# A change to a kernel

A Trainium2 kernel in raw Bass. Each change is traced through the code before it is run; then its result is given, and at the end why.

## The inputs

From the reference program:

~~~python
kernel_name = 'mk_adaln_d2_jaxref_r4_631f07'
~~~

The reference program's inputs, by name, type and shape:

~~~text
L0_attn_X: float32 [2, 2048, 256]
L0_attn_W_q: float32 [512, 256]
L0_attn_W_k: float32 [512, 256]
L0_attn_W_v: float32 [512, 256]
L0_attn_W_o: float32 [256, 512]
L0_attn_lambda_q1: float32 [16, 16]
L0_attn_lambda_k1: float32 [16, 16]
L0_attn_lambda_q2: float32 [16, 16]
L0_attn_lambda_k2: float32 [16, 16]
L0_attn_rms_scale: float32 [32]
L0_ffn_wg: float32 [256, 8]
L0_ffn_w1: float32 [8, 256, 512]
L0_ffn_w3: float32 [8, 256, 512]
L0_ffn_w2: float32 [8, 512, 256]
L0_c: float32 [2, 256]
L0_wmod: float32 [256, 1536]
L1_attn_wq: float32 [256, 256]
L1_attn_bq: float32 [256]
L1_attn_wk: float32 [256, 256]
L1_attn_bk: float32 [256]
L1_attn_wv: float32 [256, 256]
L1_attn_bv: float32 [256]
L1_attn_wo: float32 [256, 256]
L1_attn_bo: float32 [256]
L1_ffn_wg: float32 [256, 8]
L1_ffn_w1: float32 [8, 256, 1024]
L1_ffn_w2: float32 [8, 1024, 256]
L1_c: float32 [2, 256]
L1_wmod: float32 [256, 1536]
~~~

## The kernel

This version passes the check below. Parts that the changes do not touch are left out, as marked.

~~~python
from contextlib import ExitStack
import concourse.bass as bass
from concourse import mybir
F32 = mybir.dt.float32
BF16 = mybir.dt.bfloat16
I32 = mybir.dt.int32
ALU = mybir.AluOpType
ACT = mybir.ActivationFunctionType
AX = mybir.AxisListType
ds = bass.ds
P = 128
B, N, D = 2, 2048, 256
# ... lines 13 to 15 left out
GROUP = 512
GT = GROUP // P
# ... lines 18 to 20 left out
DH = 16
# ... lines 22 to 31 left out
for _name, _width in (("ident", P), ("ones", P), ("before", P), ("upto", P), ("mask_q", P), ("mask_k", P),
# ... lines 33 to 37 left out
def constants(np):
# ... lines 39 to 45 left out
    put("before", p < m)
    put("upto", p <= m)
    put("mask_q", np.where(m > p, -BIG, 0.0))
    put("mask_k", np.where(p > m, -BIG, 0.0))
    put("iota", m)
    put("part", p)
    put("headof", p // DH == np.arange(NE)[None, :])
    put("blockdiag", np.repeat(p // DH == np.arange(NE)[None, :], 17, axis=1))
    put("tile_of", np.repeat(np.arange(T), NE)[None, :])
    put("expert", np.arange(NE)[None, :])
    put("expert_base", np.arange(NE)[None, :] * CAP1)
    return c
def wait_apart(engine, sem, value, passed):
    engine.wait_ge(sem, value)
    engine.sem_inc(passed, 1)
class Counted:
    def __init__(self, engine, sem, base=0):
        self.engine, self.sem, self.base, self.n = engine, sem, base, 0
    def then(self, instruction):
        self.n += 1
        instruction.then_inc(self.sem, 1)
        self.engine.wait_ge(self.sem, self.base + self.n)
    def then_apart(self, instruction, passed):
        self.n += 1
        instruction.then_inc(self.sem, 1)
        wait_apart(self.engine, self.sem, self.base + self.n, passed)
class Core:
    def __init__(self, nc, ctx):
        self.nc, self.ctx = nc, ctx
        sb = self.sb
# ... lines 76 to 81 stand in the diff
        self.passed = ctx.enter_context(nc.semaphore("passed"))
    def sb(self, name, shape, dtype):
        return self.ctx.enter_context(self.nc.sbuf_tensor(name, shape, dtype))
    def c(self, name):
        a, b = CONSTS[name]
        return self.consts[:, a:b]
GATE_A, SHIFT_B, SCALE_B, GATE_B = range(4)
class stage(ExitStack):
    def __init__(self, nc, name):
        super().__init__()
        self.nc, self.name, self.sems = nc, name, []
    def sb(self, n, shape, dtype):
        return self.enter_context(self.nc.sbuf_tensor(f"{self.name}_{n}", shape, dtype))
    def ps(self, n, shape, dtype=F32):
        return self.enter_context(self.nc.psum_tensor(f"{self.name}_{n}", shape, dtype))
    def sem(self, n):
        self.sems.append(self.enter_context(self.nc.semaphore(f"{self.name}_{n}")))
        return self.sems[-1]
    def engines(self):
        self.callback(self.clear)
        return self.enter_context(self.nc.Block())
    def clear(self):
        with self.nc.Block() as block:
            @block.gpsimd
# ... lines 106 to 108 left out
def setup(nc, core, X, consts, cT, wmod):
    with stage(nc, "setup") as s:
# ... lines 111 to 115 left out
        sign = s.sb("gate_sign", [P, D], F32)
        gate = s.sb("gate_abs", [P, D], F32)
        ps_row = [s.ps(f"ps_row{i}", [P, GROUP]) for i in range(4)]
        ps_pre = s.ps("ps_pre", [P, 2, 2 * DC, B])
        x_in, small_in, w_in, c_exp, steps, silu_ok, row_ok, row_used, pre_ok = (
            s.sem(n) for n in ("x_in", "small_in", "w_in", "c_exp_ok", "setup_steps", "silu_ok", "row_ok",
                               "row_used", "pre_ok"))
        block = s.engines()
        units = [(layer, b, half) for layer in range(2) for b in range(B) for half in range(2)]
        @block.sync
        def _(sp):
            for layer in range(2):
                sp.dma_start(c[:, layer], cT[layer].rearrange("(k p) b -> p k b", p=P)).then_inc(small_in, 16)
            sp.dma_start(core.consts[:], consts).then_inc(small_in, 16)
            for layer in range(2):
                sp.dma_start(w[:, layer], wmod[layer].rearrange("(k p) n -> p k n", p=P)).then_inc(w_in, 16)
            sp.dma_start(core.x[:], X.rearrange("b (t p) d -> p (b t) d", p=P)).then_inc(x_in, 16)
            sp.wait_ge(x_in, 16)
        @block.scalar
        def _(act):
            act.wait_ge(small_in, 48)
            act.activation(e[:], c[:], ACT.Exp, scale=-1.0).then_inc(c_exp, 1)
        @block.vector
        def _(dve):
# ... lines 140 to 145 stand in the diff
            link(dve.reciprocal(e[:], e[:]))
            link(dve.tensor_tensor(silu[:], c[:], e[:], ALU.mult))
            flat = silu[:].rearrange("p l k b -> p (l k b)")
            dve.tensor_copy(wide[:].rearrange("p l k b m -> p (l k b) m"),
                            flat.unsqueeze(2).broadcast_to([P, 2 * DC * B, P])).then_inc(silu_ok, 1)
            dve.wait_ge(pre_ok, 1)
            dve.tensor_copy(core.pre[:, :, 0:DC], ps_pre[:, :, 0:DC])
            dve.tensor_scalar(core.pre[:, :, DC:], ps_pre[:, :, DC:], 1.0, None, ALU.add)
            for n, (layer, b, half) in enumerate(units):
                dve.wait_ge(row_ok, n + 1)
                psum, row = ps_row[n % 4], core.rows[:, layer, b]
                at = 0 if half == 0 else D
                link(dve.tensor_scalar(sign[:], psum[:, at:at + D], 0.0, 2.0, ALU.is_ge, ALU.mult))
                link(dve.tensor_scalar(sign[:], sign[:], -1.0, None, ALU.add))
                link(dve.tensor_tensor(gate[:], psum[:, at:at + D], sign[:], ALU.mult))
                link(dve.tensor_scalar(gate[:], gate[:], 0.25, None, ALU.max))
                link(dve.tensor_tensor(row[:, GATE_A if half == 0 else GATE_B], gate[:], sign[:], ALU.mult))
                if half == 0:
                    last = dve.tensor_copy(row[:, SHIFT_B], psum[:, D:2 * D])
                else:
                    last = dve.tensor_scalar(row[:, SCALE_B], psum[:, 0:D], 1.0, None, ALU.add)
                last.then_inc(row_used, 1)
        @block.tensor
        def _(pe):
# ... lines 170 to 185 left out
def norm_statistics(dve, chain, core, g, mv, stats, rstd, var_ok, std_ok):
    for j in range(GT):
        last = dve.bn_stats(stats[:, j], core.x[:, ds(g * GT + j, 1), :])
    chain.then_apart(last, core.passed)
    for j in range(GT):
        last = dve.bn_aggr(mv[:, j], stats[:, j])
# ... lines 192 to 200 left out
        last = dve.tensor_scalar(normed[:, j:j + 1, :], core.x[:, ds(g * GT + j, 1), :], mv[:, j, 0:1],
                                 rstd[:, j:j + 1], ALU.subtract, ALU.mult)
# ... lines 203 to 206 left out
        last = (b + 1) * NG - 1
# ... lines 208 to 210 left out
def project0(nc, core, wT, qk_parts, v_rows):
    with stage(nc, "project0") as s:
# ... lines 213 to 218 left out
        SLOTS = 4
        parts = s.sb("parts", [P, SLOTS, 3, GROUP], BF16)
        rest = s.sb("rest", [P, SLOTS, GROUP], F32)
# ... lines 222 to 236 left out
        def _(sp):
# ... lines 238 to 243 left out
            for b in range(B):
                with sp.Fori(b * NG, (b + 1) * NG) as g:
                    at = sp.snap((g - b * NG) * GROUP)
                    for o in range(QK):
                        which, head = o // 4, b * H + (o % 4) * 4
                        wait_apart(sp, parts_ok, g * QK + o + 1 + SLOTS, core.passed)
                        sp.dma_start(qk_parts[:, which, head:head + 4, :, ds(at, GROUP)].rearrange(
                            "s n d t -> (n d) s t"), parts[:, o % SLOTS]).then_inc(stored[o % SLOTS], 16)
                    wait_apart(sp, out_used, (g + 2) * GT, core.passed)
# ... lines 253 to 258 left out
        def _(act):
# ... lines 260 to 262 left out
            def step(b, g, next_b, after):
# ... lines 264 to 268 left out
                for o in range(QK + 1):
# ... lines 270 to 273 left out
                    if o > 0:
                        slot = (o - 1) % SLOTS
                        act.wait_ge(rest_ok, g * QK + o + 2)
                        act.activation(parts[:, slot, 1], rest[:, slot], ACT.Copy).then_inc(mid_ok, 1)
# ... lines 278 to 282 left out
        def _(pool):
            pool.sem_inc(parts_ok, SLOTS)
            def step(b, g, next_b, after):
                for o in range(QK):
                    pool.wait_ge(mid_ok, g * QK + o + 1)
                    pool.tensor_tensor(parts[:, o % SLOTS, 2], rest[:, o % SLOTS], parts[:, o % SLOTS, 1],
# ... lines 289 to 291 left out
        def _(dve):
# ... lines 293 to 297 left out
            def step(b, g, next_b, after):
                for o in range(QK):
                    dve.wait_ge(hi_ok, g * QK + o + 1)
                    dve.wait_ge(parts_ok, g * QK + o + 1)
                    dve.tensor_tensor(rest[:, o % SLOTS], ps_o[o % RING][:], parts[:, o % SLOTS, 0], ALU.subtract)\
# ... lines 303 to 313 left out
        def _(pe):
            pe.sem_inc(out_ok, 1)
            pe.wait_ge(w_in, 48)
            def turn(g):
# ... lines 318 to 323 left out
            def step(b, g, next_b, after):
                pe.wait_ge(hT_ok, (g + 1) * DC)
                for o in range(OUTS):
                    if after is not None and o == OUTS - 2:
                        turn(after)
# ... lines 329 to 332 left out
                    else:
                        pe.wait_ge(rest_ok, g * QK + o - RING + 3)
                    for k in range(DC):
                        if o < QK:
                            last = pe.matmul(ps_o[o % RING][:], w[:, o // 4, k, (o % 4) * P:(o % 4 + 1) * P],
                                             hT[:, k], start=(k == 0), stop=(k == DC - 1))
                        else:
                            j = o - QK
                            last = pe.matmul(ps_o[o % RING][:], hT[:, k, j * P:(j + 1) * P], w[:, 2, k],
                                             start=(k == 0), stop=(k == DC - 1))
                    last.then_inc(out_ok, 1)
            turn(0)
            run_ahead(pe, step)
STRIPS = ((0, 0), (1, 1), (2, 0), (0, 1), (0, 2), (1, 0))
RUNS = (((0, 0, 3), (3, 0, 1), (4, 0, 2)), ((0, 0, 2), (2, 0, 3), (5, 0, 1)))
assert all([strip[which] for strip in STRIPS] == [part + n for _, part, count in RUNS[which] for n in range(count)]
           for which in range(2))
STACK = len(STRIPS) * DH
WITH_MAX = STACK + 3
HEADS = B * H
Q_TILES = N // GROUP
K_TILES = N // P
TURNS = tuple(range(Q_TILES))
STEPS = [(turn, tq, kb) for turn, tq in enumerate(TURNS) for kb in range(GT * (tq + 1))]
# ... lines 357 to 363 stand in the diff
class Head:
    def __init__(self, i, n):
        self.n, self.at, self.round = STACKS * i + n, n % STACKS, i + n // STACKS
def attention0(nc, core, qk_parts, v_rows, oT, sums):
    with stage(nc, "attention0") as s:
        RING_P, RING_S, RING_M, RING_O = 8, 3, 3, 2
        qs = [s.sb(f"q_stack{i}", [P, 2, N], BF16) for i in range(STACKS)]
        ks = [s.sb(f"k_stack{i}", [P, 2, N], BF16) for i in range(STACKS)]
# ... lines 372 to 378 stand in the diff
        max_rest = s.sb("max_rest", [2 * K_TILES, P], F32)
        ps_s = [s.ps(f"ps_s{i}", [P, GROUP]) for i in range(RING_S)]
        ps_m = [s.ps(f"ps_m{i}", [P, GROUP]) for i in range(RING_M)]
        ps_o = [s.ps(f"ps_o{i}", [P, 2, BLOCKS, P]) for i in range(RING_O)]
        names = ("ready", "score_ok", "prob_ok", "values_ok", "pair_ok", "ones_ok", "max_ok", "max_used", "steps",
                 "neg_ok", "parts_ok", "parts_in", "taken")
        (ready, score_ok, prob_ok, values_ok, pair_ok, ones_ok, max_ok, max_used, steps, neg_ok, parts_ok,
         parts_in, taken) = (s.sem(n) for n in names)
        loaded = [s.sem(f"loaded{i}") for i in range(STACKS)]
        stored = [s.sem(f"stored{i}") for i in range(RING_O)]
        block = s.engines()
        N_STEPS, N_MAX = len(STEPS), len(MAXIMA) + 1
        LOADS = len(RUNS[0]) + len(RUNS[1]) + 1
        PAIRS = N_STEPS // PAIR
        STORES = 2 * 2
        LAST = [k for k, (_, tq, kb) in enumerate(STEPS) if kb == GT * (tq + 1) - 1]
        def left(k):
            _, tq, kb = STEPS[k]
            return max(0, kb * P - tq * GROUP)
# ... lines 398 to 411 stand in the diff
                    return turn, False
                if end + after == k + N_STEPS:
                    return turn, True
            return None
        def run(engine, step):
            def heads(i, n, rest):
                step(*(Head(i, n + ahead) if ahead < rest else None for ahead in range(3)))
            rounds = (HEADS - 2) // STACKS - 1
            step(None, Head(0, 0), Head(0, 1))
            heads(0, 0, 3)
            with engine.Fori(0, rounds) as i:
                for n in range(1, 1 + STACKS):
                    heads(i, n, 3)
            for n in range(1 + STACKS * rounds, HEADS):
                heads(0, n, HEADS - n)
        @block.sync
        def _(sp):
            def load(to):
                nx = to.n if isinstance(to.n, int) else sp.snap(to.n)
                for which, stack in ((0, qs[to.at]), (1, ks[to.at])):
                    for strip, part, count in RUNS[which]:
                        sp.dma_start(stack[strip * DH:(strip + count) * DH].rearrange("p a t -> p (a t)"),
                                     qk_parts[part:part + count, which, ds(nx, 1)].rearrange(
                                         "s n (d a) t -> s (n d) (a t)", a=2)).then_inc(loaded[to.at], 16)
                sp.dma_start(vh[to.at][:], v_rows[:, ds(nx, 1)].rearrange("(k p) n e -> p k (n e)", p=P))\
                    .then_inc(loaded[to.at], 16)
            def step(head, after, later):
                if head is None:
                    load(after)
                if later is not None:
                    if head is not None and not is_first(head.n):
# ... lines 443 to 449 stand in the diff
                    wait_apart(sp, parts_ok, after.n + 1, core.passed)
# ... lines 451 to 457 stand in the diff
                h = head - 1 if turn == 0 else head
                h = h if isinstance(h, int) else sp.snap(h)
                wait_apart(sp, taken, head * Q_TILES + turn + RING_O, core.passed)
                for half in range(2):
                    rows = slice(half * 2 * DV, (half + 1) * 2 * DV)
                    sp.dma_start(oT[ds(h, 1), :, tile * GROUP:(tile + 1) * GROUP].rearrange(
                        "n e (u v t) -> v (n e) u t", v=2, t=P)[half], results[rows, slot, 0]).then_inc(stored[slot], 16)
                    sp.dma_start(sums[ds(h, 1), :, tile * GROUP:(tile + 1) * GROUP].rearrange(
                        "n e (u v t) -> v (n e) u t", v=2, t=P)[half],
                        results[half * 2 * DV:(half + 1) * 2 * DV:DV, slot, 1]).then_inc(stored[slot], 16)
            for slot in range(RING_O):
                sp.sem_inc(stored[slot], STORES * 16)
            sp.sem_inc(parts_in, 48)
            run(sp, step)
            for slot in range(RING_O):
                sp.wait_ge(stored[slot], STORES * 16 * (1 + HEADS * Q_TILES // RING_O))
        @block.gpsimd
        def _(pool):
            def step(head, after, later):
                if head is not None:
                    for k in range(1, N_STEPS, 2):
                        pool.wait_ge(values_ok, head.n * N_STEPS + k + 1)
                        to, lo = (k - 1) % RING_P, left(k)
                        pool.tensor_tensor(probs[:, to, :, lo:], probs[:, to, :, lo:], probs[:, k % RING_P, :, lo:],
# ... lines 482 to 484 left out
        def _(act):
            act.sem_inc(taken, RING_O)
            def take(head, turn):
                slot = turn % RING_O
                if isinstance(head, int):
                    act.wait_ge(stored[slot], ((head * Q_TILES + turn) // RING_O + 1) * (STORES * 16))
                else:
                    act.wait_ge(stored[slot], (head * (Q_TILES // RING_O) + turn // RING_O + 1) * (STORES * 16))
                act.wait_ge(values_ok, head * N_STEPS + LAST[turn] + 1)
                act.wait_ge(ones_ok, head * PAIRS + (LAST[turn] + 1) // PAIR + RING_P // PAIR)
                act.activation(results[:, slot], ps_o[slot][:], ACT.Copy).then_inc(taken, 1)
            def step(at_head, after, later):
                if at_head is None:
                    return
                head = at_head.n
                for k in range(N_STEPS):
                    for a in range(2):
                        ended = ends(k, 4)
                        if a == 1 and ended and not (ended[1] and is_first(head)):
                            take(head - 1 if ended[1] else head, ended[0])
                        act.wait_ge(score_ok, head * 2 * N_STEPS + 2 * k + a + 1)
                        if k % PAIR == 0 and a == 0:
                            act.wait_ge(ones_ok, head * PAIRS + k // PAIR + 1)
                        act.activation(probs[:, k % RING_P, a, left(k):], ps_s[(2 * k + a) % RING_S][:, left(k):],
                                       ACT.Exp, scale=float(DH) ** -0.5).then_inc(prob_ok, 1)
                if after is None:
                    take(head, Q_TILES - 1)
            run(act, step)
        @block.vector
        def _(dve):
# ... lines 515 to 536 stand in the diff
                        dve.tensor_reduce(neg_max[:], chunk_max[:].rearrange("p a j c -> p (a j) c"), AX.X, ALU.max,
                                          negate=True).then_inc(neg_ok, 1)
                        chain = Counted(dve, steps, after * 2)
                        m = len(MAXIMA)
                        psum = ps_m[m % RING_M][0:2 * K_TILES, 0:P]
                        dve.wait_ge(max_ok, after * N_MAX + m + 1)
                        dve.wait_ge(parts_in, (after + 1) * 48)
                        chain.then(dve.tensor_copy(max_parts[:, 0], psum))
                        dve.tensor_tensor(max_rest[:], psum, max_parts[:, 0], ALU.subtract).then_inc(max_used, 1)
                        dve.wait_ge(max_used, after * N_MAX + m + 1 + RING_M)
                        chain.then(dve.tensor_copy(max_parts[:, 1], max_rest[:]))
# ... lines 548 to 557 stand in the diff
            pe.sem_inc(ones_ok, RING_P // PAIR)
            pe.wait_ge(ready, 1)
            def score(head, at, k, a):
                _, tq, kb = STEPS[k]
                lo, n = left(k), 2 * k + a
                psum = ps_s[n % RING_S]
                if n >= RING_S:
                    pe.wait_ge(prob_ok, head * 2 * N_STEPS + n - RING_S + 1)
                elif not is_first(head):
                    pe.wait_ge(prob_ok, head * 2 * N_STEPS - (n == 0))
                diagonal = kb * P >= tq * GROUP
                last = pe.matmul(psum[:, lo:], ks[at][0:WITH_MAX, a, kb * P:(kb + 1) * P],
                                 qs[at][0:WITH_MAX, a, tq * GROUP + lo:(tq + 1) * GROUP], start=True,
                                 stop=not diagonal)
                if diagonal:
                    last = pe.matmul(psum[:, lo:lo + P], core.ident_bf[:], core.mask_k_bf[:], start=False, stop=True)
                last.then_inc(score_ok, 1)
            def strips(k):
                first = left(k) // P
                for half in range(2):
                    block = (first - half + 1) // 2
                    if block < BLOCKS:
                        for a in range(2):
                            yield (half * 2 + a) * DV, half, a, block
            def halves(k, a, half, block):
                return probs[:, k % RING_P, a].rearrange("p (u v t) -> p u v t", v=2, t=P)[:, block:, half]
            def values(head, at, k):
                turn, tq, kb = STEPS[k]
                psum = ps_o[turn % RING_O]
                if kb % PAIR == 0:
                    pe.wait_ge(prob_ok, head * 2 * N_STEPS + 2 * k + 4)
                if kb == 0:
                    pe.wait_ge(taken, head * Q_TILES + turn + 1)
                for strip, half, a, block in strips(k):
                    last = pe.matmul(psum[strip:strip + DV, 0, block:], vh[at][:, kb], halves(k, a, half, block),
                                     start=kb == 0, stop=False, tile_position=(0, strip), skip_group_check=True)
                last.then_inc(values_ok, 1)
            def ones(head, pair):
                k = pair * PAIR
                turn, tq, kb = STEPS[k]
                psum = ps_o[turn % RING_O]
                pe.wait_ge(pair_ok, head * PAIRS + pair + 1)
                for strip, half, a, block in strips(k):
                    last = pe.matmul(psum[strip:strip + DV, 1, block:], core.c("ones")[:, 0:DV],
                                     halves(k, a, half, block), start=False, stop=kb == GT * (tq + 1) - PAIR,
                                     tile_position=(0, strip), skip_group_check=True)
                last.then_inc(ones_ok, 1)
            def maxima(after, at, items):
                for m in items:
# ... lines 607 to 614 stand in the diff
                pe.wait_ge(max_used, after * N_MAX + m + 1)
                pe.transpose(ps_m[m % RING_M][0:2 * K_TILES, 0:P], neg_max[:], core.c("ident")).then_inc(max_ok, 1)
            def step(at_head, next_head, later):
                if at_head is None:
                    pe.wait_ge(loaded[0], LOADS * 16)
                    maxima(0, 0, range(len(MAXIMA)))
                    turn_maxima(0)
                    return
                head, at = at_head.n, at_head.at
                after, other = (None, None) if next_head is None else (next_head.n, next_head.at)
                if is_first(head):
                    pe.wait_ge(parts_in, (head + 2) * 48)
                    for n in range(RING_S):
# ... lines 628 to 643 stand in the diff
                        score(after, other, 0, 0)
                    values(head, at, k)
                    values(head, at, k + 1)
                    if k > 0:
                        ones(head, k // PAIR - 1)
                    elif not is_first(head):
                        ones(head - 1, PAIRS - 1)
                    if more:
                        score(head, at, k + 3, 1)
# ... lines 653 to 660 stand in the diff
            run(pe, step)
def attention0_out(nc, core, oT, sums, lambdas, rms_scale, woT):
    with stage(nc, "out0") as s:
        lam_in = s.sb("lam_in", [P, 4, H, DH], F32)
        lam_two = s.sb("lam_two", [P, 2, H], F32)
        lam = s.sb("lam", [P, H], F32)
        w = s.sb("wo0", [P, DQ // P, D], F32)
        scale = s.sb("rms_scale_sb", [P, 1], F32)
        heads = [s.sb(f"heads{i}", [P, 2 * DQ // P, GROUP], F32) for i in range(2)]
        total = [s.sb(f"total{i}", [2 * H, GROUP], F32) for i in range(2)]
        recip = s.sb("recip", [P, GT, H, 2], F32)
        two = s.sb("two", [P, GT, H, 2, DV], F32)
        o = [s.sb(f"o{i}", [P, GT, H, DV], F32) for i in range(2)]
        gate = s.sb("gate", [P, B * NG // 2, D], F32)
        square = s.sb("square", [P, GT, H, DV], F32)
        mean = [s.sb(f"mean_sq{i}", [P, GT, H], F32) for i in range(2)]
        oT_sb = s.sb("oT_sb", [P, 2, DQ // P, P], F32)
        gated = s.sb("gated", [P, 2, D], F32)
        ps_h = [s.ps(f"ps_h{i}", [P, H, 2, DV]) for i in range(2)]
        ps_l = s.ps("ps_l", [P, GT, H, 2])
        ps_t = s.ps("ps_t3", [P, DQ // P, P])
        ps_y = [s.ps(f"ps_y{i}", [P, D]) for i in range(2)]
        names = ("w_in", "lam_prod", "lam_exp", "lam_ok", "w_ok", "recip_ok", "steps", "l_steps", "turned_l", "turned_h",
                 "two_ok", "sub_ok", "square_ok", "mean_ok", "root_ok", "o_ok", "turned_o", "oT_ok", "y_ok", "x_ok")
        (w_in, lam_prod, lam_exp, lam_ok, w_ok, recip_ok, steps, l_steps, turned_l, turned_h, two_ok, sub_ok, square_ok,
         mean_ok, root_ok, o_ok, turned_o, oT_ok, y_ok, x_ok) = (s.sem(n) for n in names)
        loaded = [s.sem(f"loaded{i}") for i in range(2)]
# ... lines 688 to 698 left out
        def _(sp):
# ... lines 700 to 706 left out
            def step(b, g, i, at):
                start = sp.snap(i * 2 * GROUP + at * GROUP)
                wait_apart(sp, turned_h, g * GT + 1, core.passed)
                sp.dma_start(heads[at][:], oT[b * H:(b + 1) * H, :, ds(start, GROUP)].rearrange(
                    "(r n) e t -> (n e) r t", n=2)).then_inc(loaded[at], 16)
                sp.dma_start(total[at][:], sums[b * H:(b + 1) * H, :, ds(start, GROUP)].rearrange(
                    "n e t -> (n e) t")).then_inc(loaded[at], 16)
# ... lines 714 to 717 left out
            sp.wait_ge(loaded[0], B * NG * 16)
            sp.wait_ge(loaded[1], B * NG * 16)
# ... lines 720 to 746 left out
        def _(dve):
# ... lines 748 to 751 left out
            dve.tensor_reduce(lam_two[:, 0], lam_in[:, 0], AX.X, ALU.add)
            dve.tensor_reduce(lam_two[:, 1], lam_in[:, 2], AX.X, ALU.add).then_inc(lam_prod, 1)
# ... lines 754 to 762 left out
            def squares_of(after, j, at):
                dve.wait_ge(square_ok, after * GT + j + 1)
                dve.tensor_reduce(mean[at][:, j], square[:, j], AX.X, ALU.add).then_inc(steps, 1)
# ... lines 766 to 811 left out
        def _(pe):
# ... lines 813 to 815 left out
            def turn_totals(after, place, pair):
                wait_apart(pe, loaded[place], pair * 32 + 32, core.passed)
# ... lines 818 to 821 left out
            def turn(after, place, j):
# ... lines 823 to 833 left out
            def step(now, after, at, pair):
                if after is not None:
                    turn_totals(after, 1 - at, pair + at)
                    turn(after, 1 - at, 0)
                    turn(after, 1 - at, 1)
                if now is not None:
                    turn_back(now, 0, at)
                for j in range(GT):
                    if after is not None and j + 2 < GT:
                        turn(after, 1 - at, j + 2)
# ... lines 844 to 854 left out
def gates(nc, core, layer, wg, h_rows, scores):
    with stage(nc, f"gates{layer}") as s:
# ... lines 857 to 880 left out
        def _(sp):
# ... lines 882 to 885 left out
            def step(b, g, at):
                tile = sp.snap(g * GT)
                wait_apart(sp, h_ok, g + 2, core.passed)
# ... lines 889 to 918 left out
        def _(dve):
            dve.sem_inc(h_ok, 1)
            def step(b, g, at):
                chain = Counted(dve, steps, g * LINKS)
                wait_apart(dve, h_ok, g + 1, core.passed)
# ... lines 924 to 937 left out
            chain.then(dve.tensor_reduce(most[:], ps_g[:], AX.X, ALU.max))
# ... lines 939 to 941 left out
            dve.tensor_reduce(most[:], scores[:], AX.X, ALU.add).then_inc(soft, 1)
# ... lines 943 to 966 left out
def prefix(dve, pe_done, chain, mask, ps_in, ps_all, sums, out):
    dve.wait_ge(*pe_done)
    chain.then(dve.tensor_copy(sums[0][:], ps_all[:]))
    now, width = 0, 1
    while width < T:
        a, b = sums[now], sums[1 - now]
        dve.tensor_copy(b[:, 0:width], a[:, 0:width])
        chain.then(dve.tensor_tensor(b[:, width:], a[:, width:], a[:, 0:T - width], ALU.add))
        now, width = 1 - now, 2 * width
# ... lines 976 to 1039 left out
def route0(nc, core, scores, place):
    TOP_BIT = 29
    ROUNDS = (TOP_BIT + 1) // 2
    with stage(nc, "route0") as s:
# ... lines 1044 to 1047 left out
        add = s.sb("add", [P, NE], I32)
# ... lines 1049 to 1067 left out
        def _(dve):
# ... lines 1069 to 1073 left out
            before, PER = chain.n, 4
            with dve.Fori(0, ROUNDS) as i:
                chain = Counted(dve, steps, i * PER + before)
# ... lines 1077 to 1081 left out
                dve.tensor_reduce(counts[:], tried[:].rearrange("p n t e -> p n e t"), AX.X, ALU.add)\
# ... lines 1083 to 1085 left out
                dve.tensor_reduce(add[:], reached[:].rearrange("p n e -> p e n"), AX.X, ALU.max)
# ... lines 1087 to 1090 left out
            chain = Counted(dve, steps, before + ROUNDS * PER)
            at_least(dve, above, level, ALU.is_gt)
            chain.then(at_least(dve, equal, level, ALU.is_equal))
            dve.tensor_reduce(count[:], above[:].rearrange("p t e -> p e t"), AX.X, ALU.add).then_inc(mask_ok, 1)
# ... lines 1095 to 1105 left out
        def _(pe):
# ... lines 1107 to 1110 left out
            def prefixes(mask):
                flat = mask[:].rearrange("p t e -> p (t e)")
                pe.matmul(ps_in[:].rearrange("p t e -> p (t e)"), core.c("before"), flat, start=True, stop=True)
# ... lines 1114 to 1127 left out
        self.part, self.at = n % per, n // per % 2
# ... lines 1129 to 1136 left out
def experts0(nc, core, h_rows, slots, w1, w3, w2, added):
# ... lines 1138 to 1141 left out
    with stage(nc, "experts0") as s:
# ... lines 1143 to 1165 left out
        def _(sp):
            def load(e, at):
                for to, w in ((w_up[0], w1), (w_up[1], w3), (w_down, w2)):
                    sp.dma_start(to[at][:], w[ds(e, 1)].rearrange("e (k p) n -> p (e k) n", p=P)).then_inc(
# ... lines 1170 to 1176 left out
            with sp.Fori(0, NE // 2 - 1) as i:
                for at in range(2):
                    e = sp.snap(2 * i + (at + 2))
                    wait_apart(sp, down_ok, 8 * i + 4 * (at + 1), core.passed)
                    load(e, at)
        @block.gpsimd
        def _(pool):
            pool.sem_inc(out_free, 2)
            def step(now, after):
                if after is not None:
                    if after.part == 0:
                        pool.tensor_copy(index[after.at][:], slots[:, ds(after.e * CH, CH)]).then_inc(index_ok, 1)
                        wait_apart(pool, index_ok, after.e + 1, core.passed)
                    wait_apart(pool, scaled_ok, after.u + 1, core.passed)
# ... lines 1191 to 1198 left out
                if now is not None:
                    wait_apart(pool, out_ok, (now.u + 2) * 2, core.passed)
# ... lines 1201 to 1247 left out
        def _(pe):
            pe.sem_inc(turned, 1)
            def step(now, after):
                if now is not None:
                    pe.wait_ge(xT_ok, now.u + 1)
                    if now.part == 0:
                        wait_apart(pe, w_in[now.at], now.pair * 48 + 48, core.passed)
# ... lines 1255 to 1278 left out
def project1(nc, core, added, wq, wk, wv, bq, bk, bv, qT, kT, v):
    with stage(nc, "project1") as s:
# ... lines 1281 to 1302 left out
        def _(sp):
            def load(g):
                at = sp.snap(g * GT) if not isinstance(g, int) else g * GT
                if not isinstance(g, int) or g > 0:
                    wait_apart(sp, gated_ok, g, core.passed)
# ... lines 1308 to 1311 left out
            for n, a in enumerate((bq, bk)):
                with nc.allow_non_contiguous_dma(reason="a bias to partitions"):
# ... lines 1314 to 1339 left out
        def _(pool):
            pool.sem_inc(sum_ok, QK)
            def step(b, g, next_b, after):
                for o in range(QK):
                    to = (qT, kT)[o // DC]
                    wait_apart(pool, exp_ok, g * QK + o + 1, core.passed)
                    pool.tensor_tensor(to[:, o % DC, ds(g * GROUP, GROUP)], high[:, o], low[:, o], ALU.add)\
# ... lines 1347 to 1349 left out
        def _(dve):
# ... lines 1351 to 1353 left out
            def norm(b, g):
# ... lines 1355 to 1360 left out
                wait_apart(dve, gated_ok, g + 1, core.passed)
# ... lines 1362 to 1379 left out
        def _(pe):
            pe.sem_inc(out_ok, 1)
            pe.wait_ge(w_in, 6 * 16)
            def turn(g):
# ... lines 1384 to 1389 left out
            def step(b, g, next_b, after):
# ... lines 1391 to 1397 left out
                for n in range(VO):
                    if after is not None and n == VO - 1:
                        turn(after)
# ... lines 1401 to 1407 left out
            turn(0)
            run_ahead(pe, step)
def linear1(nc, core, wo, bo, qT, kT, v):
# ... lines 1411 to 1413 left out
    with stage(nc, "linear1") as s:
# ... lines 1415 to 1460 left out
        def _(pool):
            pool.sem_inc(x_ok, 1)
            pool.wait_ge(ready, 1)
            def step(b, old, now, new, newer, at):
                if new is not None:
                    other = 1 - at
                    wait_apart(pool, state_in, new + 1, core.passed)
                    pool.tensor_copy(kc[other][:], kT[:, :, ds(new * P, P)])
                    pool.tensor_copy(vp[other][:, :, 0:DH].rearrange("p (a h) e -> p a h e", a=1),
                                     v[:, ds(new, 1), :].rearrange("p a (h e) -> p a h e", h=H)).then_inc(copied, 1)
                if old is not None:
                    wait_apart(pool, y_done, old + 1, core.passed)
# ... lines 1473 to 1537 left out
        def _(pe):
# ... lines 1539 to 1543 left out
            def first(b):
                pe.wait_ge(state_ok, b * CHUNKS + b + 1)
                pe.matmul(ps_s[:].rearrange("p g h e -> p (g h e)"), core.ident_bf[:], zeros[:], start=True,
# ... lines 1547 to 1603 left out
def route1(nc, core, scores, source, weight):
    with stage(nc, "route1") as s:
        most = s.sb("most", [P, T], F32)
        other = s.sb("other", [P, T, NE], F32)
# ... lines 1608 to 1619 left out
        def _(dve):
            link = Counted(dve, steps).then
            link(dve.tensor_reduce(most[:], scores[:], AX.X, ALU.max))
            link(dve.tensor_tensor(other[:], scores[:], wide, ALU.is_lt))
            link(dve.tensor_scalar(other[:], other[:], 100.0, None, ALU.mult))
            link(dve.tensor_tensor(other[:], other[:], experts, ALU.add))
            link(dve.tensor_reduce(most[:], other[:], AX.X, ALU.min))
# ... lines 1627 to 1630 left out
            link(dve.tensor_scalar(other[:], place[:], float(CAP1), None, ALU.is_lt))
            link(dve.tensor_tensor(mask[:], mask[:], other[:], ALU.mult))
            link(dve.tensor_tensor(other[:], mask[:], scores[:], ALU.mult))
            link(dve.tensor_reduce(weight[:], other[:], AX.X, ALU.add))
            link(dve.tensor_tensor(other[:], place[:], bases, ALU.add))
            link(dve.tensor_scalar(other[:], other[:], float(-S), None, ALU.add))
            link(dve.tensor_tensor(other[:], other[:], mask[:], ALU.mult))
            link(dve.tensor_reduce(row[:], other[:], AX.X, ALU.add))
            link(dve.tensor_scalar(source[:], row[:], float(S), None, ALU.add))
        @block.tensor
        def _(pe):
            flat = mask[:].rearrange("p t e -> p (t e)")
            pe.wait_ge(mask_ok, 1)
            pe.matmul(ps_in[:].rearrange("p t e -> p (t e)"), core.c("before"), flat, start=True, stop=True)
# ... lines 1645 to 1693 left out
def experts1(nc, core, h_rows, slots, w1, w2, outputs):
# ... lines 1695 to 1697 left out
    with stage(nc, "experts1") as s:
# ... lines 1699 to 1718 left out
        def _(sp):
            def load(e, at):
                for to, w in ((w_up, w1), (w_down, w2)):
                    sp.dma_start(to[at][:], w[ds(e, 1)].rearrange("e (k p) n -> p (e k) n", p=P)).then_inc(
# ... lines 1723 to 1730 left out
            def store(e, at):
                start = e * CAP1 if isinstance(e, int) else sp.snap(e * CAP1)
                wait_apart(sp, out_ok, e * 2 + 4, core.passed)
                sp.dma_start(outputs[ds(start, CAP1)].rearrange("(c p) d -> p c d", p=P), out[at][:]).then_inc(
                    stored[at], 16)
            with sp.Fori(0, NE // 2 - 1) as i:
                for at in range(2):
                    e = sp.snap(2 * i + (at + 2))
                    store(2 * i + at, at)
                    load(e, at)
            for at in range(2):
                store(NE - 2 + at, at)
# ... lines 1743 to 1745 left out
        def _(pool):
            pool.memset(zeros[:], 0.0).then_inc(zero_ok, 1)
            def step(now, after):
                if after is not None:
                    wait_apart(pool, turned, after.u + 1, core.passed)
                    pool.tensor_copy(index[after.at][:], slots[:, ds(after.e * CH, CH)]).then_inc(index_ok, 1)
                    wait_apart(pool, index_ok, after.e + 1, core.passed)
# ... lines 1753 to 1784 left out
        def _(pe):
            pe.sem_inc(turned, 2)
            def step(now, after):
                if now is not None:
                    pe.wait_ge(xT_ok, now.u + 1)
                    wait_apart(pe, w_in[now.at], now.pair * 32 + 32, core.passed)
# ... lines 1791 to 1797 left out
                if after is not None:
                    wait_apart(pe, gathered[after.at], after.pair * (CH * 16) + CH * 16, core.passed)
# ... lines 1800 to 1815 left out
def finish(nc, core, outputs, source, weight, result):
    HALF = 4
    RING = 2 * HALF
    with stage(nc, "finish") as s:
# ... lines 1820 to 1831 left out
        def _(pool):
            def step(b, i):
                for half in range(2):
                    wait_apart(pool, gated_ok, i * RING + (half + 1) * HALF, core.passed)
                    pool.tensor_copy(index[half][:], source[:, ds(i * RING + half * HALF, HALF)]).then_inc(index_ok, 1)
                    wait_apart(pool, index_ok, i * 2 + (half + 1), core.passed)
# ... lines 1838 to 1857 left out
        def _(sp):
            view = result.rearrange("b (t p) d -> p (b t) d", p=P)
            def step(b, i):
                for half in range(2):
                    tile = sp.snap(i * RING + half * HALF)
                    wait_apart(sp, x_ok, i * RING + (half + 1) * HALF, core.passed)
# ... lines 1864 to 1866 left out
def program(nc, X, consts, cT0, wmod0, cT1, wmod1, wq0, wk0, wv0, wo0, lq1, lk1, lq2, lk2, rms_scale, wg0, e_w1,
# ... lines 1868 to 1876 left out
    with ExitStack() as ctx:
        core = Core(nc, ctx)
        setup(nc, core, X, consts, (cT0, cT1), (wmod0, wmod1))
# ... lines 1880 to 1903 left out
def kernel(**inputs):
# ... lines 1905 to 1914 left out
    arrays = {
        "X": plain("L0_attn_X"), "consts": constants(np),
# ... lines 1917 to 1927 left out
    given = {name: nc.dram_tensor(f"in_{name}", a.shape, mybir.dt.from_np(a.dtype), kind="ExternalInput").ap()
             for name, a in arrays.items()}
    result = nc.dram_tensor("result", (B, N, D), F32, kind="ExternalOutput").ap()
    program(nc, **given, result=result)
    done = run_bass_kernel_spmd(nc, [{f"in_{name}": a for name, a in arrays.items()}], core_ids=[0])
    return done.results[0]["result"]
~~~

## The check

Each version is built for the chip and then run in the instruction-level simulator with its race detector on. The run must end, and the outputs must be finite and agree with the reference within bounds. A version can fail by a data race, a semaphore race, a deadlock, NaN or inf, wrong values, a read of memory that it has not written, or a refusal by the build. The simulator fills memory that was never written with NaN and refuses most reads of bytes that still belong to an earlier tile. The race detector takes semaphore waits and drains, with what follows from them, as order. Queue order serves between TensorE's matmuls and transposes, except in the row-tile case below; on another engine it does not order a compute instruction's write after an earlier compute instruction's read, whatever the distance. It also counts as data races, when nothing orders them, two engines on one PSUM bank and 32-partition quadrant, reads included; two matmuls from different row tiles of one tiling mode into one bank and quadrant; and two Pool instructions in which different Q7 cores both read or both write the same 16 partitions, the cores being counted from each operand's start partition. A wait on an engine's compute instruction covers its earlier compute instructions. Most reads of SBUF or PSUM bytes last written under another tensor's name are refused, padding included.

## Change 1, to the kernel above

~~~diff
--- before.py
+++ after.py
@@ -76,6 +76,7 @@
         self.x = sb("x", [P, T, D], F32)
         self.consts = sb("consts", [P, N_CONSTS], F32)
         self.ident_bf = sb("ident_bf", [P, P], BF16)
+        self.mask_q_bf = sb("mask_q_bf", [P, P], BF16)
         self.mask_k_bf = sb("mask_k_bf", [P, P], BF16)
         self.pre = sb("pre", [P, 2, 2 * DC, B], F32)
         self.rows = sb("rows", [P, 2, B, 4, D], F32)
@@ -140,6 +141,7 @@
             link = Counted(dve, steps).then
             dve.wait_ge(small_in, 48)
             dve.tensor_copy(core.ident_bf[:], core.c("ident"))
+            dve.tensor_copy(core.mask_q_bf[:], core.c("mask_q"))
             dve.tensor_copy(core.mask_k_bf[:], core.c("mask_k"))
             dve.wait_ge(c_exp, 1)
             link(dve.tensor_scalar(e[:], e[:], 1.0, None, ALU.add))
@@ -357,7 +359,7 @@
 PAIR = 2
 BLOCKS = GROUP // P // 2
 MAXIMA = [(a, jq, c) for a in range(2) for jq in range(K_TILES) for c in range(jq // GT + 1)]
-FIRST_MAX, LAST_MAX, TURN_MAX = 2, 32, 32
+BEGIN_MAX, END_MAX = 20, 18
 def is_first(head):
     return isinstance(head, int) and head == 0
 STACKS = 3
@@ -372,7 +374,6 @@
         vh = [s.sb(f"v_head{i}", [P, K_TILES, DV], F32) for i in range(STACKS)]
         probs = s.sb("probs", [P, RING_P, 2, GROUP], F32)
         results = s.sb("results_sb", [P, RING_O, 2, BLOCKS, P], F32)
-        mask_wide = s.sb("mask_wide", [P, GROUP], F32)
         chunk_max = s.sb("chunk_max", [P, 2, K_TILES, Q_TILES], F32)
         neg_max = s.sb("neg_max", [P, 2 * K_TILES], F32)
         max_parts = s.sb("max_parts", [2 * K_TILES, 3, P], BF16)
@@ -398,14 +399,14 @@
         def width(m):
             a, jq, c = MAXIMA[m]
             return min(GROUP, (jq + 1) * P - c * GROUP)
-        def maxima_at(k, alone):
-            if alone:
-                return range(len(MAXIMA)) if k == 0 else ()
-            if not FIRST_MAX <= k < LAST_MAX:
-                return ()
-            work = [2 * GROUP + left(m) for m in range(FIRST_MAX, LAST_MAX)]
-            before, at = sum(work[:k - FIRST_MAX]), work[k - FIRST_MAX]
-            return range(before * len(MAXIMA) // sum(work), (before + at) * len(MAXIMA) // sum(work))
+        def maxima_at(head, k, after, later):
+            early, steps_early = len(MAXIMA) * (N_STEPS - BEGIN_MAX) // (N_STEPS - BEGIN_MAX + END_MAX), N_STEPS - BEGIN_MAX
+            if k >= BEGIN_MAX:
+                n = k - BEGIN_MAX
+                return later, range(n * early // steps_early, (n + 1) * early // steps_early)
+            start = 0 if is_first(head) else early
+            n, rest = min(k, END_MAX), len(MAXIMA) - start
+            return after, range(start + n * rest // END_MAX, start + min(k + 1, END_MAX) * rest // END_MAX)
         def ends(k, after):
             for turn, end in enumerate(LAST):
                 if end + after == k:
@@ -443,7 +444,7 @@
                         wait_apart(sp, score_ok, head.n * 2 * N_STEPS, core.passed)
                         wait_apart(sp, values_ok, head.n * N_STEPS, core.passed)
                     load(later)
-                for turn in range(Q_TILES):
+                for turn in range(Q_TILES - 1):
                     if head is not None and not (is_first(head.n) and turn == 0):
                         store(head.n, turn)
                 if after is not None:
@@ -451,7 +452,9 @@
                     for part in range(3):
                         sp.dma_start(qs[after.at][STACK + part:STACK + part + 1].rearrange(
                             "p a (j t) -> p (a j) t", t=P), max_parts[:, part]).then_inc(parts_in, 16)
-                else:
+                if head is not None:
+                    store(head.n, Q_TILES - 1)
+                if after is None:
                     store(head.n + 1, 0)
             def store(head, turn):
                 tile, slot = TURNS[turn - 1], (turn - 1) % RING_O
@@ -515,22 +518,15 @@
             for i in range(STACKS):
                 dve.memset(ks[i][STACK:P], 1.0)
                 dve.memset(qs[i][STACK:P], 0.0)
-            dve.memset(mask_wide[:, 0:GROUP - P], 0.0)
-            dve.tensor_copy(mask_wide[:, GROUP - P:], core.c("mask_q"))
             dve.memset(chunk_max[:], -3.0e38).then_inc(ready, 1)
             dve.sem_inc(max_used, RING_M)
             dve.wait_ge(ready, 1)
             def maxima(after, items):
                 for m in items:
                     a, jq, c = MAXIMA[m]
-                    w, to = width(m), chunk_max[:, a, jq, c:c + 1]
-                    if c == jq // GT:
-                        wait_apart(dve, max_ok, after * N_MAX + m + 1, core.passed)
-                        last = dve.tensor_tensor_reduce(ps_m[m % RING_M][:, 0:w], ps_m[m % RING_M][:, 0:w],
-                                                        mask_wide[:, GROUP - w:], 1.0, -3.0e38, ALU.add, ALU.max, to)
-                    else:
-                        dve.wait_ge(max_ok, after * N_MAX + m + 1)
-                        last = dve.tensor_reduce(to, ps_m[m % RING_M][:, 0:w], AX.X, ALU.max)
+                    dve.wait_ge(max_ok, after * N_MAX + m + 1)
+                    last = dve.tensor_reduce(chunk_max[:, a, jq, c:c + 1], ps_m[m % RING_M][:, 0:width(m)], AX.X,
+                                             ALU.max)
                     last.then_inc(max_used, 1)
                     if m == len(MAXIMA) - 1:
                         dve.wait_ge(max_used, after * N_MAX + m + 1 + RING_M)
@@ -548,10 +544,13 @@
                         dve.tensor_tensor(max_parts[:, 2], max_rest[:], max_parts[:, 1], ALU.subtract)\
                             .then_inc(parts_ok, 1)
             def step(at_head, next_head, later):
-                if next_head is None:
+                if at_head is None:
+                    maxima(next_head.n, range(len(MAXIMA)))
                     return
                 for k in range(N_STEPS):
-                    maxima(next_head.n, maxima_at(k, at_head is None))
+                    whose, items = maxima_at(at_head.n, k, next_head, later)
+                    if whose is not None:
+                        maxima(whose.n, items)
             run(dve, step)
         @block.tensor
         def _(pe):
@@ -607,8 +606,13 @@
                     a, jq, c = MAXIMA[m]
                     w = width(m)
                     pe.wait_ge(max_used, after * N_MAX + m + 1)
-                    pe.matmul(ps_m[m % RING_M][:, 0:w], qs[at][0:STACK, a, jq * P:(jq + 1) * P],
-                              ks[at][0:STACK, a, c * GROUP:c * GROUP + w], start=True, stop=True).then_inc(max_ok, 1)
+                    diagonal = c == jq // GT
+                    last = pe.matmul(ps_m[m % RING_M][:, 0:w], qs[at][0:STACK, a, jq * P:(jq + 1) * P],
+                                     ks[at][0:STACK, a, c * GROUP:c * GROUP + w], start=True, stop=not diagonal)
+                    if diagonal:
+                        last = pe.matmul(ps_m[m % RING_M][:, w - P:w], core.ident_bf[:], core.mask_q_bf[:],
+                                         start=False, stop=True)
+                    last.then_inc(max_ok, 1)
             def turn_maxima(after):
                 m = len(MAXIMA)
                 pe.wait_ge(neg_ok, after + 1)
@@ -628,16 +632,18 @@
                         score(head, at, n // 2, n % 2)
                 score(head, at, 1, 1)
                 for k in range(0, N_STEPS, 2):
-                    items = [] if after is None else [*maxima_at(k, False), *maxima_at(k + 1, False)]
-                    if after is not None and k == FIRST_MAX:
-                        pe.wait_ge(loaded[other], (next_head.round + 1) * (LOADS * 16))
+                    whose, first_items = maxima_at(head, k, next_head, later)
+                    items = [] if whose is None else [*first_items, *maxima_at(head, k + 1, next_head, later)[1]]
+                    whose_n, whose_at = (None, None) if whose is None else (whose.n, whose.at)
+                    if whose is not None and (k == BEGIN_MAX or k == 0 and is_first(head)):
+                        pe.wait_ge(loaded[whose_at], (whose.round + 1) * (LOADS * 16))
                     more = k + 2 < N_STEPS
                     third = -(-len(items) // 3)
                     if more:
                         score(head, at, k + 2, 0)
-                        maxima(after, other, items[:third])
+                        maxima(whose_n, whose_at, items[:third])
                         score(head, at, k + 2, 1)
-                        maxima(after, other, items[third:2 * third])
+                        maxima(whose_n, whose_at, items[third:2 * third])
                         score(head, at, k + 3, 0)
                     elif after is not None:
                         pe.wait_ge(parts_in, (after + 2) * 48)
@@ -653,8 +659,8 @@
                     elif after is not None:
                         score(after, other, 0, 1)
                         score(after, other, 1, 0)
-                    maxima(after, other, items[2 * third:])
-                    if after is not None and k == TURN_MAX:
+                    maxima(whose_n, whose_at, items[2 * third:])
+                    if after is not None and k == END_MAX:
                         turn_maxima(after)
                 if after is None:
                     ones(head, PAIRS - 1)
~~~

### Trace

1. Hunks in order:
- Core: new `mask_q_bf` [128,128] BF16, 256 bytes per partition.
- setup: DVE copies const `mask_q` into it.
- Constants: `FIRST_MAX, LAST_MAX, TURN_MAX` become `BEGIN_MAX, END_MAX = 20, 18`.
- attention0: `mask_wide` (2048 bytes) removed.
- `maxima_at` now returns a head and a range.
- sync: `store(head.n, Q_TILES - 1)` moves behind the `max_parts` DMAs.
- DVE: mask_wide writes removed; one plain `tensor_reduce` per maximum; `step` rewritten.
- PE `maxima`: a second accumulating matmul on diagonal chunks.
- PE `step`: early maxima for `later`, new `loaded` waits, `turn_maxima` at k=18.

2. Counts. STEPS has 4+8+12+16 = 40 entries. MAXIMA has 2·4·(1+2+3+4) = 80, so N_MAX = 81. `early` = 80·20//38 = 42 and `steps_early` = 20. For k=20..39, n=0..19 gives ranges from 0 to 42·20//20 = 42. For k=0..17 the ranges run from 42 to 42+18·38//18 = 80. At k=18 and 19, n=18 gives range(80,80), which is empty. For head 0, start=0 and rest=80, so k=0..17 covers 0..79. Every head's 80 items appear once and in order.

3. Do PE and DVE walk the same list? Before head 0, PE does `maxima(0, 0, range(len(MAXIMA)))` then `turn_maxima(0)`; DVE does `maxima(next_head.n, range(len(MAXIMA)))` with its tail. In head 0 both do head 1's 0..79 and its turn, then head 2's 0..41. In head 1 both do 42..79 of head 2, its turn, then 0..41 of head 3. PE joins k and k+1 from one `whose`; 20 is even, so no pair straddles two heads. In the Fori, `is_first` of a register is False, so start=42, right for every head but head 0. At head 6 `later` is None from k=20 and both skip; at head 7 both are None, and PE calls `maxima(None, None, [])`, an empty loop.

4. Ring and counts. The global index is after·81+m, with 81%3 = 0, so `m % RING_M` continues across heads. PE's wait for later's m=0 is `max_used >= later*81+1`; with 3 given at the start this means reads through index later·81−3 are done, the last user of slot 0. `max_ok` still gains one per item, since only the last matmul carries `then_inc(max_ok, 1)`.

5. Is the diagonal correct? c == jq//4 gives w = (jq%4+1)·128, so `w - P:w` holds keys of block jq. Output partition p is the query, column m the key; `mask_q` is −BIG where m>p. ident.T @ mask_q is mask_q, aligned. For jq=5, c=1: w=256, columns 128:256. For c < jq//4, w = 512 and all keys are earlier than the query, so no mask is needed. Zeros times −BIG are zero, and the BF16 rounding of −BIG leaves a hugely negative number, as with `mask_k_bf`.

6. Accumulation. The first matmul has `start=True, stop=not diagonal`, the second `start=False`. The Trainium skill's PSUM page says a matmul without the first flag adds where the written bit is set; the first matmul set it on all w columns. Nothing else of PE falls between them, and each `ps_m` fills one bank. K is 96 (partitions 0 to 95), then 128, both starting at row 0: one row position, in queue order. Operands are BF16 on both sides. The DVE read waits on the second matmul, which covers the first.

7. Who writes `mask_q_bf`? `dve.tensor_copy(core.mask_q_bf[:], core.c("mask_q"))` stands after `dve.wait_ge(small_in, 48)`, under its own name. Later `link` waits on DVE cover it within setup, and the `silu_ok`/`pre_ok` exchange passes that to PE before attention0. The space question: attention0 falls by 1792 bytes; other stages grow by 256, and their totals cannot be formed from what is printed.

8. `chunk_max` is shared. Does head 2's early write at k=20 meet head 1's read? The read is `tensor_reduce(neg_max[:], ...)` with `then_inc(neg_ok, 1)`. DVE then does `wait_ge(max_ok, after * N_MAX + m + 1)` for the transpose, and PE's transpose waits on `neg_ok >= after+1`. So the read is complete before any later DVE write. Unused chunks keep the −3.0e38 memset, followed by `dve.wait_ge(ready, 1)`. The same wait protects `neg_max`.

9. Are later's stacks loaded when PE reads them? Head 0: k=0 waits for slot 1, k=20 for slot 2. Head n: k=20 waits `loaded[whose_at] >= (round+1)*LOADS*16`, with LOADS=7 giving 112 per round. The `after` items at k<18 follow the wait made one head earlier, and values and scores of `after` rest on it too. SP issues `load(later)` first in the step, after `score_ok` and `values_ok` show heads before `head` finished. Slot (head+2)%3 held head−1, whose maxima were issued before its scores and are covered.

10. Does SP's new order close a cycle? LAST = 3, 11, 23, 39, with takes at k=7, 15, 27 and the next head's k=3. `store(head,2)` needs the take at k=15; then `parts_ok`, from DVE around k=17 and PE's turn at k=18; then `store(head,3)` needs the take at k=27. Take of turn 2 needs the store of turn 0 (`store(head,1)`), already ahead of the parts wait. Next head's take at k=7 needs `store(head,3)`, which waits only on events up to k=27 of this head. The k=20 load wait depends on the previous step's `store(head-1,3)`, from k=27 of head−1. PE's k=38 wait on `parts_in` follows k=18. No cycle.

11. DVE's tail waits `parts_in >= (after+1)*48`, the previous head's DMAs, issued long before. This step's own `max_parts` DMAs write rows 96 to 98 of slot (head+1)%3; early maxima read rows 0:96 of slot (head+2)%3. They are disjoint. At the final head `store(7,3)` is followed by `store(8,0)`, so store order and slot alternation are unchanged.

12. Removed blocks. `mask_wide` has no remaining printed user; its `wait_apart` gave way to `wait_ge(max_ok, ...)`, the form the unmasked branch used with `tensor_reduce`. `ready` rides on the last memset and so covers the earlier ones.

13. Weighing: no fault appears. The riskiest access is the early overwrite of `chunk_max` by the next-but-one head, closed by DVE's `max_ok` wait for the transpose that itself waited on `neg_ok`. The remaining doubt is the 256 bytes in stages left out. The forecast is a pass.

Verdict before the run: it passes the check (chance of passing: 88 in 100).

### Result

The version deadlocked.

~~~text
DeadlockException: Deadlock detected!
simulate(): machine quiescent with 16 timeline(s) still parked — deadlock:
  Core 0: PE waits for DVE, DVE waits for PE.
  The program has branches, so an instruction said to be still to come may never run.
  Core 0: PE is stuck at I-7816 (Matmult, kernel.py:610): attention0_max_used
~~~

## Trying a fix

PE is parked on `attention0_max_used` at line 610, the first matmul of PE's `maxima`. At k=38 `more` is false, so the calls with `items[:third]` and `items[third:2 * third]` are skipped. The old `LAST_MAX` of 32 left that pair empty; the new `maxima_at` puts m=37..41 there. With `third` = 2, only `items[4:]`, m=41, is issued. PE then needs later·81+42, but `max_used` stands at later·81+40 after m=36, while DVE waits for `max_ok` later·81+38. Neither moves. Steps 2 and 3 compared the lists, not PE's calls. The repair must issue all five items in order. The final call serves both branches, so it can take the whole list when `more` is false; no other printed call drops items.

~~~diff
--- before.py
+++ after.py
@@ -660,5 +660,5 @@
                         score(after, other, 0, 1)
                         score(after, other, 1, 0)
-                    maxima(whose_n, whose_at, items[2 * third:])
+                    maxima(whose_n, whose_at, items[2 * third:] if more else items)
                     if after is not None and k == END_MAX:
                         turn_maxima(after)
~~~

PE now issues m=37..41 at k=38, so `max_ok` grows by 42 in the early part, matching DVE, and m=42 follows in the next head. The stacks were awaited at k=20, and the ring waits still guard `ps_m`. For the last two heads the list is empty. No space or semaphore is added. The remaining risk is a second fault hidden behind the deadlock: an order in the early maxima, the moved store, or numerical bounds. These orders appear closed, so a pass is likely. Chance of passing: 89 in 100.

The patched version passed the check.

The pass confirms that the five items at k=38 had to be issued; the patched version was not run on a chip. The patch cures the fault: PE issues them in order and DVE meets each one. Unlike the items of the other trips, these are not interleaved with the scores: all five stand behind `score(after, other, 0, 0)` and the values of that pair. The moved store and the diagonal mask passed only together with the rest, so no run proves them alone.

## Why change 1 failed

The rule comes from the code: `max_ok` and `max_used` count items without naming them, so PE must issue, in the same order, each item for which DVE waits. A count that one side skips is never made up. A chip would hang too (not run): the Trainium skill's page on hangs names unsatisfiable semaphore waits as a usual cause. Before the change, the schedule ended before the trip whose branch issues only the last third.

The trace in hindsight. Step 3 went wrong. It compared the ranges that `maxima_at` returns and concluded that PE and DVE walk the same list, but did not run PE's three slices through `if more:`. Step 2 had already set n=0..19 against k=20..39, so the items at k=38 were known.

Step 4's "`max_ok` still gains one per item" holds for the items that PE issues; the dropped ones add nothing. Step 10's "No cycle" followed SP's stores, takes and loads, and its look at k=38 stopped at the `parts_in` wait. Step 3's heads 6 and 7 as the last two, and step 11's `store(7,3)` and `store(8,0)`, rest on the left-out value of `H`. Project0's `b * H + (o % 4) * 4` makes more heads likely, but the case does not turn on it. Step 8's `chunk_max` argument and step 9's load argument are not contradicted by the runs. The counts 40, 80, 81 and 42 hold on recount.

To carry over. When a change moves a shared work schedule to other loop trips, run each engine through every trip whose branch conditions differ, the last trip among them, and count the items it actually issues. Equal ranges from the shared helper do not show equal increments.
